# Attention operand buffers are allocated before preparation, and the first causal load and the fill of ones move into the classification phase

A Trainium2 kernel in raw Bass, reviewed for correctness before it was run.

## The reference

~~~python
import numpy as np
import jax
import jax.numpy as jnp
def _softmax(x, axis=-1):
    return jax.nn.softmax(x, axis=axis)
def _gelu(x):
    return jax.nn.gelu(x, approximate=True)
def _silu(x):
    return jax.nn.silu(x)
def _sigmoid(x):
    return jax.nn.sigmoid(x)
def _layernorm(x, axis=-1, eps=1e-05):
    m = jnp.mean(x, axis=axis, keepdims=True)
    v = jnp.var(x, axis=axis, keepdims=True)
    return (x - m) / jnp.sqrt(v + eps)
def _scatter_add(tgt, idx, src, axis=0):
    return tgt.at[idx].add(src)
def _segment_sum(src, seg, n):
    return jax.ops.segment_sum(src, seg, n)
kernel_name = 'mk_prb_d1_jaxref_r4_065ae3'
def setup_inputs(seed: int=0):
    np.random.seed(seed)
    _w = jnp.asarray
    def _L0_attn_setup():
        import jax, jax.numpy as jnp
        import numpy as np
        N_HEAD = 16
        MASK_SCALE = 10000.0
        def _shaped_attention(x, W_attn, alpha, beta, gamma):
            B, T, C = x.shape
            H = N_HEAD
            hd = C // H
            qk = jnp.einsum('btc,oc->bto', x, W_attn)
            q, k = jnp.split(qk, 2, axis=-1)
            q = q.reshape(B, T, H, hd).transpose(0, 2, 1, 3)
            k = k.reshape(B, T, H, hd).transpose(0, 2, 1, 3)
            v = x.reshape(B, T, H, hd).transpose(0, 2, 1, 3)
            scores = jnp.einsum('bhqd,bhkd->bhqk', q, k) * hd ** (-0.5)
            tril = jnp.tril(jnp.ones((T, T), dtype=bool))
            scores = jnp.where(tril, scores, -jnp.inf)
            att = jax.nn.softmax(scores, axis=-1)
            Id = jax.nn.softmax(jnp.eye(T, dtype=jnp.float32) * MASK_SCALE, axis=-1)
            MC = jax.nn.softmax(tril.astype(jnp.float32) * MASK_SCALE, axis=-1)
            shaped = beta * att + alpha * Id[None, None] - gamma * MC[None, None]
            y = jnp.einsum('bhqk,bhkd->bhqd', shaped, v)
            return y.transpose(0, 2, 1, 3).reshape(B, T, C)
        key = jax.random.key(seed)
        k1, k2 = jax.random.split(key)
        B, T, C = (2, 512, 256)
        x = jax.random.normal(k1, (B, T, C), dtype=jnp.float32)
        W_attn = jax.random.normal(k2, (2 * C, C), dtype=jnp.float32) * 0.02
        alpha = jnp.array(1.0, dtype=jnp.float32)
        beta = jnp.array(0.1, dtype=jnp.float32)
        gamma = jnp.array(0.1, dtype=jnp.float32)
        return {'x': x, 'W_attn': W_attn, 'alpha': alpha, 'beta': beta, 'gamma': gamma}
    _L0_attn_in = _L0_attn_setup()
    def _L0_ffn_setup():
        import jax, jax.numpy as jnp
        import numpy as np
        B, N, C, H, REG = (1, 2309, 256, 16, 5)
        D = C // H
        key = jax.random.key(seed)
        k0, k1, k2, k3 = jax.random.split(key, 4)
        x = jax.random.normal(k0, (B, N, C), dtype=jnp.float32)
        g_info = jax.random.normal(k1, (12, 2, C), dtype=jnp.float32)
        W_qkv = jax.random.normal(k2, (C, 3 * C), dtype=jnp.float32) * 0.02
        W_proj = jax.random.normal(k3, (C, C), dtype=jnp.float32) * 0.02
        b_proj = jnp.zeros((C,), dtype=jnp.float32)
        return {'x': x, 'g_info': g_info, 'W_qkv': W_qkv, 'W_proj': W_proj, 'b_proj': b_proj}
    _L0_ffn_in = _L0_ffn_setup()
    _d = {'L0_attn_x': _L0_attn_in['x'], 'L0_attn_W_attn': _L0_attn_in['W_attn'], 'L0_attn_alpha': _L0_attn_in['alpha'], 'L0_attn_beta': _L0_attn_in['beta'], 'L0_attn_gamma': _L0_attn_in['gamma'], 'L0_ffn_g_info': _L0_ffn_in['g_info'], 'L0_ffn_W_qkv': _L0_ffn_in['W_qkv'], 'L0_ffn_W_proj': _L0_ffn_in['W_proj'], 'L0_ffn_b_proj': _L0_ffn_in['b_proj']}
    _x0 = _d['L0_attn_x']
    _d['L0_attn_x'] = jax.random.normal(jax.random.fold_in(jax.random.key(seed), 1), (4, 2048, 256), dtype=_x0.dtype)
    del _x0
    return _d
def reference(L0_attn_x, L0_attn_W_attn, L0_attn_alpha, L0_attn_beta, L0_attn_gamma, L0_ffn_g_info, L0_ffn_W_qkv, L0_ffn_W_proj, L0_ffn_b_proj):
    def _L0_attn_ref(x, W_attn, alpha, beta, gamma):
        import jax, jax.numpy as jnp
        import numpy as np
        N_HEAD = 16
        MASK_SCALE = 10000.0
        def _shaped_attention(x, W_attn, alpha, beta, gamma):
            B, T, C = x.shape
            H = N_HEAD
            hd = C // H
            qk = jnp.einsum('btc,oc->bto', x, W_attn)
            q, k = jnp.split(qk, 2, axis=-1)
            q = q.reshape(B, T, H, hd).transpose(0, 2, 1, 3)
            k = k.reshape(B, T, H, hd).transpose(0, 2, 1, 3)
            v = x.reshape(B, T, H, hd).transpose(0, 2, 1, 3)
            scores = jnp.einsum('bhqd,bhkd->bhqk', q, k) * hd ** (-0.5)
            tril = jnp.tril(jnp.ones((T, T), dtype=bool))
            scores = jnp.where(tril, scores, -jnp.inf)
            att = jax.nn.softmax(scores, axis=-1)
            Id = jax.nn.softmax(jnp.eye(T, dtype=jnp.float32) * MASK_SCALE, axis=-1)
            MC = jax.nn.softmax(tril.astype(jnp.float32) * MASK_SCALE, axis=-1)
            shaped = beta * att + alpha * Id[None, None] - gamma * MC[None, None]
            y = jnp.einsum('bhqk,bhkd->bhqd', shaped, v)
            return y.transpose(0, 2, 1, 3).reshape(B, T, C)
        return _shaped_attention(x, W_attn, alpha, beta, gamma)
    def _L0_ffn_ref(x, g_info, W_qkv, W_proj, b_proj):
        import jax, jax.numpy as jnp
        import numpy as np
        B, N, C, H, REG = (1, 2309, 256, 16, 5)
        D = C // H
        Bx, Nx, Cx = x.shape
        scale = D ** (-0.5)
        qkv = (x @ W_qkv).reshape(Bx, Nx, 3, H, D)
        q, k, v = (qkv[:, :, 0], qkv[:, :, 1], qkv[:, :, 2])
        g_layer = g_info[0].reshape(-1, H, D)
        q_g = g_layer[0]
        q_pure = q[:, REG:]
        q_n = q_pure / jnp.linalg.norm(q_pure, axis=-1, keepdims=True)
        qg_n = q_g / jnp.linalg.norm(q_g, axis=-1, keepdims=True)
        sim = (qg_n[None, None] * q_n).sum(-1).mean(-1)
        sim = (sim - sim.min()) / (sim.max() - sim.min())
        pos = sim > 0.9
        logits = jnp.einsum('bqhd,bkhd->bhqk', q * scale, k)
        def masked_attn(tok_mask):
            key_mask = jnp.concatenate([jnp.ones((Bx, REG), bool), tok_mask], axis=1)
            l = jnp.where(key_mask[:, None, None, :], logits, -jnp.inf)
            a = jax.nn.softmax(l, axis=-1)
            return jnp.einsum('bhqk,bkhd->bqhd', a, v)
        x_pos = masked_attn(pos)
        x_neg = masked_attn(~pos)
        reg_out = (x_pos[:, :REG] + x_neg[:, :REG]) * 0.5
        tok_out = jnp.where(pos[:, :, None, None], x_pos[:, REG:], x_neg[:, REG:])
        out = jnp.concatenate([reg_out, tok_out], axis=1).reshape(Bx, Nx, Cx)
        return out @ W_proj + b_proj
    x = L0_attn_x
    xn = _layernorm(x, axis=-1)
    x = x + _L0_attn_ref(xn, L0_attn_W_attn, L0_attn_alpha, L0_attn_beta, L0_attn_gamma) + _L0_ffn_ref(xn, L0_ffn_g_info, L0_ffn_W_qkv, L0_ffn_W_proj, L0_ffn_b_proj)
    return x
_drawn_inputs = setup_inputs
def setup_inputs(seed=0):
    import zlib
    import numpy as np
    out = dict(_drawn_inputs(seed))
    spreads = {'L0_ffn_b_proj': (0.0, 0.411)}
    factors = {'L0_attn_W_attn': 29.972, 'L0_ffn_g_info': 8.0, 'L0_ffn_W_qkv': 8.0, 'L0_ffn_W_proj': 8.0}
    for name, (base, spread) in spreads.items():
        noise = np.random.default_rng([zlib.crc32(name.encode()), seed]).standard_normal(out[name].shape)
        drawn = base * np.exp(spread * noise) if base else spread * noise
        out[name] = jnp.asarray(drawn.astype(out[name].dtype))
    for name, factor in factors.items():
        out[name] = (out[name] * factor).astype(out[name].dtype)
    return out
~~~

## The kernel before

This version passed the check below.

Parts that the change does not touch are left out, as marked.

~~~python
from contextlib import ExitStack
import numpy as np
import concourse.bass as bass
from concourse import mybir
F32 = mybir.dt.float32
BF16 = mybir.dt.bfloat16
ALU = mybir.AluOpType
ACT = mybir.ActivationFunctionType
AX = mybir.AxisListType
P = 128
B, T, C = 4, 2048, 256
H = 16
D = C // H
REG = 5
HG = 4
GROUPS = B * H // HG
GPB = H // HG
QB = 512
QBLOCKS = T // QB
KTILES = T // P
CHUNKS = B * QBLOCKS
KC = C // P
VW = D + 1
SPLIT_ROWS = 6 * D
Q_PART = (0, 0, 1, 0, 1, 2)
K_PART = (0, 1, 0, 2, 1, 0)
SCALE = float(D) ** -0.5
MASKED = -(2.0 ** 40)
EPS = 1e-5
LAG = 2
PRING = 4
MAX_AHEAD = 96
REG_UNIT = -1
CAUSAL, CLASS = 0, 1
def wait_apart(engine, sem, value, passed):
    engine.wait_ge(sem, value)
    engine.sem_inc(passed, 1)
def attend_plan():
    units, steps, last_step = [], [], {}
    for half in (CAUSAL, CLASS):
        for i in list(range(QBLOCKS)) + ([] if half == CAUSAL else [REG_UNIT]):
            units.append((half, i))
            n = 1 if i == REG_UNIT else (4 * (i + 1) if half == CAUSAL else KTILES)
            for j in range(n):
                steps.append((len(units) - 1, half, i, j))
            last_step[len(steps) - 1] = len(units) - 1
    return units, steps, last_step
def max_stream():
    out = []
    for half in (CAUSAL, CLASS):
        for i in range(QBLOCKS):
            blocks = [(h, t, kb) for h in range(HG) for t in range(4)
                      for kb in range((i + 1) if half == CAUSAL else QBLOCKS)]
            out += [(half, i, *blk, n == len(blocks) - 1) for n, blk in enumerate(blocks)]
    return out
def max_share(steps, stream, pos):
    if steps[pos][2] == REG_UNIT:
        return []
    per_step = len(stream) // sum(i != REG_UNIT for _, _, i, _ in steps)
    return [stream[n % len(stream)] for n in range(MAX_AHEAD + per_step * pos, MAX_AHEAD + per_step * (pos + 1))]
def attend(nc, sems, parts, values, masks, reg_rows, base, y_f, y_reg, const):
    tag = "att"
    units, steps, last_step = attend_plan()
    stream = max_stream()
    NSTEP, NUNIT = len(steps), len(units)
    MAIN = sum(i != REG_UNIT for _, i in units)
    MROW = (SPLIT_ROWS, SPLIT_ROWS + 2)
    KMAX, KEXP = MROW, (SPLIT_ROWS + 2, SPLIT_ROWS + 4)
    lead_blocks = stream[:MAX_AHEAD]
    LEAD_UNITS = sum(last for *_, last in lead_blocks)
    LEAD = MAX_AHEAD + LEAD_UNITS
    BODY = len(stream) + MAIN + NUNIT + QBLOCKS + 1
    assert BODY % 3 == 0
    LOADS = (6 * 2 + 1, 6 * 2 + 1 + 8 + 6 + 1)
    M_STEPS = 2
    LEAD_STEPS = LEAD_UNITS * M_STEPS
    BODY_STEPS = MAIN * M_STEPS + M_STEPS + NUNIT
    ROWS_DMA = 16 * 2 * HG
    def share(pos):
        return max_share(steps, stream, pos)
    with ExitStack() as ctx:
        def sb(name, shape, dt):
            return ctx.enter_context(nc.sbuf_tensor(f"{tag}_{name}", shape, dt))
        def ps(name, shape, dt):
            return ctx.enter_context(nc.psum_tensor(f"{tag}_{name}", shape, dt))
        def sem(name):
            return sems.enter_context(nc.semaphore(f"{tag}_{name}"))
        kt = [sb(f"kt{p}", [SPLIT_ROWS + 4, HG, T], BF16) for p in range(2)]
        qt = [sb(f"qt{p}", [SPLIT_ROWS + 4, HG, T], BF16) for p in range(2)]
        qr = sb("qr", [SPLIT_ROWS + 4, HG, 32], BF16)
        vt = [sb(f"vt{p}", [P, KTILES, HG, VW], F32) for p in range(2)]
        prob = sb("prob", [P, PRING, HG, QB], F32)
        o_sb = sb("o_sb", [P, 3, QB], F32)
        y_sb = sb("y_sb", [P, NUNIT, 4 * HG, D], F32)
        part_max = sb("part_max", [P, 16, QBLOCKS], F32)
        minus_max = sb("minus_max", [P, 16], F32)
        high_max = sb("high_max", [P, 16], BF16)
        packed = sb("packed", [P, 2, 16], F32)
        turned = sb("turned", [32, P], BF16)
        reg_part = sb("reg_part", [P, QBLOCKS], F32)
        reg_minus = sb("reg_minus", [P, 1], F32)
        reg_high = sb("reg_high", [P, 1], BF16)
        reg_packed = sb("reg_packed", [P, 2], F32)
        reg_turned = sb("reg_turned", [2, P], BF16)
        inv = sb("inv", [P, 2, 16], F32)
        small = [ps(f"small{s}", [P, QB], F32) for s in range(3)]
        score = ps("score", [P, 2, 2, QB], F32)
        o_ps = ps("o_ps", [P, QB], F32)
        loaded = [sem(f"loaded{p}") for p in range(2)]
        ones_set = sem("ones_set")
        cleared = sem("cleared")
        item_made = sem("item_made")
        item_used = sem("item_used")
        step_done = sem("step_done")
        max_packed = sem("max_packed")
        reg_max_packed = sem("reg_max_packed")
        rows_in = sem("rows_in")
        reg_rows_in = sem("reg_rows_in")
        score_made = sem("score_made")
# ... lines 120 to 126 left out
        passed_pool = sem("passed_pool")
        block = ctx.enter_context(nc.Block())
        def reg_lead(pos):
            return pos < NSTEP and steps[pos][1:] == (CLASS, 0, 1)
        def packed_before(pos):
            done = [(half, i) for half, i, *_, last in share(pos - 1) if last] if 0 < pos <= NSTEP else []
            return done[0] if done else None
        @block.sync
        def _(sp):
            def load(n, par):
                q_parts, k_parts = parts[2 * par], parts[2 * par + 1]
                rows = bass.ds(n * HG * D, HG * D)
                for r in range(6):
                    for dst, part in ((kt[par], k_parts[K_PART[r]]), (qt[par], q_parts[Q_PART[r]])):
                        sp.dma_start(dst[r * D:(r + 1) * D, :, :],
                                     part[rows, :].rearrange("(h d) t -> d h t", d=D)).then_inc(loaded[par], 16)
                    if par == CLASS:
                        sp.dma_start(qr[r * D:(r + 1) * D, :, :],
                                     q_parts[Q_PART[r]][rows, 0:32].rearrange("(h d) t -> d h t", d=D))\
                          .then_inc(loaded[par], 16)
                sp.dma_start(vt[par][:, :, :, :].rearrange("p k h e -> p (k h e)"),
                             values[par][bass.ds(n, 1)].rearrange("o p x -> (o p) x")).then_inc(loaded[par], 16)
                if par == CLASS:
                    for h in range(HG):
                        b = n // 4
                        sp.dma_start(kt[par][SPLIT_ROWS:SPLIT_ROWS + 2, h, :],
                                     masks[0:2, bass.ds(b, 1), :].rearrange("k o t -> k (o t)"))\
                          .then_inc(loaded[par], 16)
                        sp.dma_start(qt[par][SPLIT_ROWS:SPLIT_ROWS + 2, h, :],
                                     masks[2:4, bass.ds(b, 1), :].rearrange("k o t -> k (o t)"))\
                          .then_inc(loaded[par], 16)
                    sp.dma_start(qr[SPLIT_ROWS:SPLIT_ROWS + 2, :, :].rearrange("r h q -> r (h q)"),
                                 reg_rows).then_inc(loaded[par], 16)
            def store_rows(par, i, used):
                sp.wait_ge(item_used, used)
                for r in range(2):
                    for h in range(HG):
                        sp.dma_start(qt[par][MROW[par] + r:MROW[par] + r + 1, h, i * QB:(i + 1) * QB],
                                     turned[16 * r + 4 * h:16 * r + 4 * h + 4, :]).then_inc(rows_in, 16)
            load(0, CAUSAL)
            sp.wait_ge(ones_set, 2)
            k = 0
            for half, i, *_, last in lead_blocks:
                k += 1
                if last:
                    k += 1
                    store_rows(half, i, k)
            with sp.Fori(0, GROUPS) as it:
                k = 0
                for pos in range(NSTEP + LAG + 2):
                    if pos < NSTEP:
                        u, half, i, j = steps[pos]
                        if i == 1 and j == 0:
                            wait_apart(sp, pv_done, it * NSTEP + pos, passed_sp)
                            load((it + half) % GROUPS, 1 - half)
                        k += len(share(pos))
                        if reg_lead(pos):
                            k += QBLOCKS
                        if reg_lead(pos - 1):
                            k += 1
                            wait_apart(sp, item_used, it * BODY + (LEAD + k), passed_sp)
                            sp.dma_start(qr[SPLIT_ROWS + 2:SPLIT_ROWS + 4, :, :]
                                         .rearrange("r h q -> r (h q)"),
                                         reg_turned[:, :]).then_inc(reg_rows_in, 16)
                    if pos - LAG - 1 in last_step:
                        u = last_step[pos - LAG - 1]
                        half, i = units[u]
                        k += 1
                        if half == CLASS:
                            wait_apart(sp, item_used, it * BODY + (LEAD + k), passed_sp)
                            if i == REG_UNIT:
                                dst, src = y_reg[bass.ds(it, 1)], y_sb[0:8, u, 0:HG, :]
                            else:
                                dst, src = y_f[bass.ds(it, 1), i], y_sb[:, u, :, :]
                            sp.dma_start(dst.rearrange("o p x -> (o p) x"), src.rearrange("p a d -> p (a d)"))\
                              .then_inc(y_stored[i], 16)
                    if packed_before(pos):
                        k += 1
                        store_rows(*packed_before(pos), it * BODY + (LEAD + k))
            for stored in y_stored:
                sp.wait_ge(stored, 16 * (GROUPS + 1))
            sp.wait_ge(added, 16 * QBLOCKS * GROUPS)
            sp.wait_ge(rows_in, ROWS_DMA * (LEAD_UNITS + GROUPS * MAIN))
        @block.gpsimd
        def _(pool):
            for p in range(2):
                nc.gpsimd.memset(kt[p][SPLIT_ROWS:SPLIT_ROWS + 4, :, :], 1.0).then_inc(ones_set, 1)
            by_group = base.rearrange("(b i) p t (g e) -> i g b p t e", i=QBLOCKS, g=GPB)
            with pool.Fori(0, GROUPS) as it:
                k = 0
                for pos in range(NSTEP + LAG + 2):
                    k += len(share(pos)) if pos < NSTEP else 0
                    k += QBLOCKS * reg_lead(pos) + reg_lead(pos - 1)
                    if pos - LAG - 1 in last_step:
                        u = last_step[pos - LAG - 1]
                        half, i = units[u]
                        k += 1
                        if half == CAUSAL:
                            wait_apart(pool, item_used, it * BODY + (LEAD + k), passed_pool)
                            b, g = it // GPB, it % GPB
                            pool.dma_start(by_group[i][bass.ds(g, 1), bass.ds(b, 1)]
                                           .rearrange("g b p t e -> (g b p) t e"),
                                           y_sb[:, u, :, :].rearrange("p (t h) d -> p t (h d)", h=HG),
                                           accum_op=ALU.add).then_inc(added, 16)
                            wait_apart(pool, added, it * (16 * QBLOCKS) + 16 * (i + 1), added_free)
                    if packed_before(pos):
                        k += 1
        @block.tensor
        def _(pe):
            ident = const["ident"]
            def slot(k):
                return small[(k - LEAD) % 3]
            def max_item(par, i, h, t, kb, k, free):
                if free is not None:
                    pe.wait_ge(item_used, free)
                diag = par == CAUSAL and kb == i
                w = P * (t + 1) if diag else QB
                lhs = qt[par][0:KMAX[par], h, i * QB + t * P:i * QB + (t + 1) * P]
                mm = nc.tensor.matmul(slot(k)[:, 0:w], lhs, kt[par][0:KMAX[par], h, kb * QB:kb * QB + w],
                                      start=True, stop=not diag)
                if diag:
                    mm = nc.tensor.matmul(slot(k)[:, w - P:w], const["ident_bf"][:, :], const["mask_max"][:, :],
                                          start=False, stop=True)
                mm.then_inc(item_made, 1)
            def turn_max(k, packs, free):
                pe.wait_ge(max_packed, packs)
                pe.wait_ge(item_used, free)
                nc.tensor.transpose(slot(k)[0:32, 0:P], packed[:, :, :].rearrange("p r a -> p (r a)"),
                                    ident[:, :]).then_inc(item_made, 1)
            pe.wait_ge(ones_set, 2)
            pe.wait_ge(cleared, 1)
            pe.wait_ge(loaded[CAUSAL], 16 * LOADS[CAUSAL])
            k = 0
            for half, i, h, t, kb, last in lead_blocks:
                max_item(half, i, h, t, kb, k, k - 2 if k >= 3 else None)
                k += 1
                if last:
                    turn_max(k, i + 1, k - 2)
                    k += 1
            with pe.Fori(0, GROUPS) as it:
                k, e, main, turns = 0, 0, 0, 0
                for pos in range(NSTEP + LAG + 2):
                    if pos < NSTEP:
                        u, half, i, j = steps[pos]
                        if i == REG_UNIT:
                            pe.wait_ge(reg_rows_in, it * 16 + 16)
                            for two in range(2):
                                pe.wait_ge(exp_done, it * (2 * NSTEP) + (e - 1))
                                for j8 in range(8):
                                    for h in range(HG):
                                        jj = 8 * two + j8
                                        mm = nc.tensor.matmul(
                                            score[:, e % 2, 0, (j8 * HG + h) * 8:(j8 * HG + h) * 8 + 8],
                                            kt[half][0:KEXP[half], h, jj * P:(jj + 1) * P], qr[0:KEXP[half], h, 0:8],
                                            start=True, stop=True)
                                mm.then_inc(score_made, 1)
                                e += 1
                        else:
# ... lines 285 to 288 left out
                            if blocks[-1][0] != half and (j == 0 or share(pos - 1)[-1][0] == half):
                                pe.wait_ge(loaded[1 - half], it * (16 * LOADS[1 - half]) + 16 * LOADS[1 - half] * (1 + half))
                            lo = P * (j - 4 * i) if half == CAUSAL and j >= 4 * i else 0
                            for two in range(2):
                                if e >= 2:
                                    pe.wait_ge(exp_done, it * (2 * NSTEP) + (e - 1))
                                for hh in range(2):
                                    h = 2 * two + hh
                                    diag = half == CAUSAL and j >= 4 * i
                                    mm = nc.tensor.matmul(score[:, e % 2, hh, lo:QB],
                                                          kt[half][0:KEXP[half], h, j * P:(j + 1) * P],
                                                          qt[half][0:KEXP[half], h, i * QB + lo:(i + 1) * QB],
                                                          start=True, stop=not diag)
                                    if diag:
# ... lines 303 to 391 left out
        def _(dve):
# ... lines 393 to 401 left out
            def pack(parts_ap, minus, high, out_ap, reduced, step, packed_sem):
# ... lines 403 to 408 left out
                nc.vector.tensor_tensor(out_ap[1], minus, high, ALU.subtract).then_inc(packed_sem, 1)
            def turned_out(k, made, rows):
                dve.wait_ge(item_made, made)
                if rows is not None:
                    dve.wait_ge(rows_in, rows)
                nc.vector.tensor_copy(turned[:, :], small[(k - LEAD) % 3][0:32, 0:P]).then_inc(item_used, 1)
            def pack_unit(half, i, reduced, step):
# ... lines 416 to 425 left out
            with dve.Fori(0, GROUPS) as it:
                k, c, turns = 0, 0, 0
                for pos in range(NSTEP + LAG + 2):
# ... lines 429 to 449 left out
                    if pos - LAG - 1 in last_step:
# ... lines 451 to 454 left out
                        o = small[k % 3][0:rows, 0:32 * heads].rearrange("p (a e) -> p a e", e=32)
                        nc.vector.reciprocal(inv[0:rows, u % 2, 0:heads], o[:, :, D]).then_inc(step_done, 1)
                        c += 1
                        dve.wait_ge(step_done, it * BODY_STEPS + (LEAD_STEPS + c))
# ... lines 459 to 484 left out
def constants(nc, sems, sb, w_attn, alpha, beta, gamma, g_info, w_qkv, w_proj, b_proj):
# ... lines 486 to 497 left out
    with ExitStack() as ctx:
        w_rows = ctx.enter_context(nc.sbuf_tensor("w_rows", [P, 4, C], F32))
        sq = ctx.enter_context(nc.sbuf_tensor("sq", [P, H, D], F32))
        n2 = ctx.enter_context(nc.sbuf_tensor("n2", [P, H], F32))
        y = ctx.enter_context(nc.sbuf_tensor("y", [P, H], F32))
        t = ctx.enter_context(nc.sbuf_tensor("t", [P, H], F32))
        turned = ctx.enter_context(nc.psum_tensor("turned_w", [P, KC, 2 * C], F32))
        w_g = ctx.enter_context(nc.sbuf_tensor("w_g", [P, KC, H, D], F32))
        w_in = sems.enter_context(nc.semaphore("const_w_in"))
        rows_in = sems.enter_context(nc.semaphore("const_rows_in"))
        filled = sems.enter_context(nc.semaphore("const_filled"))
        shaped = sems.enter_context(nc.semaphore("const_shaped"))
        w_turned = sems.enter_context(nc.semaphore("const_w_turned"))
        rooted = sems.enter_context(nc.semaphore("const_rooted"))
        done = sems.enter_context(nc.semaphore("const_steps"))
# ... lines 513 to 524 left out
        @block.gpsimd
        def _(pool):
            for name, value in (("ident", 0.0), ("ident_bf", 0.0), ("mask_max", 0.0), ("mask_exp", 0.0),
                                ("upto", 1.0), ("ones", 1.0), ("head_ones", 1.0)):
                nc.gpsimd.memset(c[name][:, :], value).then_inc(filled, 1)
            pool.wait_ge(filled, 7)
            for name, sign, op, fill in (("ident", 1, ALU.not_equal, 1.0), ("ident_bf", 1, ALU.not_equal, 1.0),
                                         ("mask_max", 1, ALU.is_ge, MASKED), ("mask_exp", -1, ALU.is_ge, MASKED),
# ... lines 533 to 535 left out
            nc.gpsimd.affine_select(out=c["head_ones"][:, :], in_=c["head_ones"][:, :], compare_op=ALU.is_ge,
                                    fill=0.0, base=0, pattern=[[-D, P // D]], channel_multiplier=1)\
              .then_inc(shaped, 1)
            pool.wait_ge(shaped, 6)
            nc.gpsimd.affine_select(out=c["head_ones"][:, :], in_=c["head_ones"][:, :], compare_op=ALU.is_ge,
                                    fill=0.0, base=D - 1, pattern=[[D, P // D]], channel_multiplier=-1)\
# ... lines 542 to 585 left out
def prepare(nc, sems, x, parts, values, base_out, sims, const):
    MT = 8
    CLASS_Q = 4
    ORDER = (4, 5, 6, 7, 0, 1, 2, 3)
    VS = C + 2 * H
    with ExitStack() as ctx:
        def sb(name, shape, dt=F32):
            return ctx.enter_context(nc.sbuf_tensor(f"prep_{name}", shape, dt))
        def ps(name, shape):
            return ctx.enter_context(nc.psum_tensor(f"prep_{name}", shape, F32))
        def sem(name):
            return sems.enter_context(nc.semaphore(f"prep_{name}"))
# ... lines 598 to 649 left out
        def _(sp):
            for p in range(2):
                sp.dma_start(xs[:, p, :, :], x_v[p]).then_inc(x_in[p], 16)
            with sp.Fori(0, B) as b:
                for c in range(4):
# ... lines 655 to 664 left out
                    sp.dma_start(base_out[bass.ds(G, 1)].rearrange("o p t e -> (o p) t e"),
                                 base[:, par, :, :]).then_inc(base_stored[par], 16)
                    wait_apart(sp, v_a_made, b * 16 + (4 * c + 4), passed_sp)
                    wait_apart(sp, v_copied, b * 16 + (4 * c + 4 + 4), passed_sp)
# ... lines 669 to 721 left out
        def _(act):
# ... lines 723 to 728 left out
            with act.Fori(0, B) as b:
                for c in range(4):
# ... lines 731 to 734 left out
                    for s in range(MT):
# ... lines 736 to 740 left out
                        if s < 4:
                            if s == 0:
                                act.wait_ge(v_out[par], b * 64 + 32 * (c // 2 + 1))
                                act.wait_ge(xn_made, G + 1)
                                if c == 0:
                                    act.wait_ge(ones_set, 2)
                            nc.scalar.copy(v_a[:, par, :, s, :, 0:D],
                                           xn[:, par, s, :].rearrange("p (g h d) -> p g h d", g=GPB, d=D))\
# ... lines 749 to 757 left out
        @block.gpsimd
        def _(pool):
            pool.sem_inc(low_made, 2)
            pool.sem_inc(v_made, 4)
            for v in (v_a, v_f):
                nc.gpsimd.memset(v[:, :, :, :, :, :], 1.0).then_inc(ones_set, 1)
            nc.gpsimd.memset(acc[:, 0, 0, :], 0.0).then_inc(acc_step, 1)
            pool.wait_ge(ones_set, 2)
            with pool.Fori(0, B) as b:
                for c in range(4):
                    par, G = c % 2, b * 4 + c
                    pool.wait_ge(xn_made, G + 1)
                    for t in range(4):
                        wait_apart(pool, acc_step, b * 16 + (4 * c + t + 1), passed_pool)
                        if t < 3 or c < 3:
                            nxt = acc[:, par, t + 1, :] if t < 3 else acc[:, 1 - par, 0, :]
                            nc.gpsimd.tensor_tensor(nxt, acc[:, par, t, :], xn[:, par, t, :], ALU.add)\
                              .then_inc(acc_step, 1)
                        else:
                            nc.gpsimd.memset(acc[:, 0, 0, :], 0.0).then_inc(acc_step, 1)
                    pool.wait_ge(base_stored[par], b * 32 + 16 * (c // 2 + 1))
                    nc.gpsimd.tensor_tensor(base[:, par, :, :], xs[:, par, :, :],
                                            const["bias"][:, :].unsqueeze(1).broadcast_to([P, 4, C]), ALU.add)\
                      .then_inc(base_begun, 1)
                    pool.wait_ge(base_begun, G + 1)
                    pool.sem_inc(x_free, 1)
                    for s in range(MT):
                        pool.wait_ge(mid_made, b * (4 * MT) + (MT * c + s + 1))
                        nc.gpsimd.tensor_tensor(split[:, s % 4, 2, :], rest[:, s % 2, :], split[:, s % 4, 1, :],
                                                ALU.subtract).then_inc(low_made, 1)
        @block.vector
        def _(dve):
# ... lines 790 to 796 left out
            STAT = 9
# ... lines 798 to 819 left out
            with dve.Fori(0, B) as b:
                for c in range(4):
                    par, G = c % 2, b * 4 + c
                    for s, m in enumerate(ORDER):
# ... lines 824 to 838 left out
                        if s == 2:
                            dve.wait_ge(base_begun, G + 1)
                            nc.vector.scalar_tensor_tensor(base[:, par, :, :].rearrange("p t e -> p (t e)"),
                                                           xn[:, par, :, :].rearrange("p t e -> p (t e)"),
                                                           const["alpha"][:, :],
                                                           base[:, par, :, :].rearrange("p t e -> p (t e)"),
                                                           ALU.mult, ALU.add).then_inc(base_step, 1)
                        if s in (3, 5):
# ... lines 847 to 849 left out
                            for t in range(2 * two, 2 * two + 2):
                                nc.vector.scalar_tensor_tensor(
                                    base[:, par, t, :], p_mean[:, two, t % 2, :],
                                    const["share"][:, 4 * c + t:4 * c + t + 1],
                                    base[:, par, t, :], ALU.mult, ALU.add).then_inc(base_step, 1)
                            dve.wait_ge(base_step, b * 20 + (5 * c + 2 * two + 3))
                            dve.sem_inc(mean_used, 1)
                        if s == 4:
                            variance(1 - par, b * 32 + 16 * ((c + 1) // 2 + 1), b * (4 * 7) + 7 * (c + 1))
                        if s == 5:
                            norm(1 - par, G + 1, b * (4 * 7) + 7 * (c + 1))
def classify(nc, sems, sims, masks, reg_rows, const):
    NT = B * KTILES
    dots, norms = [sims[:, :, :, k, :].rearrange("p c t h -> p (c t) h") for k in range(2)]
    with ExitStack() as ctx:
        def sb(name, shape, dt=F32):
            return ctx.enter_context(nc.sbuf_tensor(f"class_{name}", shape, dt))
        root = sb("root", [P, NT, H])
        newton = sb("newton", [P, NT, H])
        sim = sb("sim", [P, NT])
        edge = sb("edge", [P, 2, NT])
# ... lines 871 to 873 left out
        pos = sb("pos", [P, NT])
        rows = sb("rows", [P, 4, NT])
        rows_t = sb("rows_t", [P, 2, P], BF16)
        reg = sb("reg", [2, P], BF16)
        p_rows = ctx.enter_context(nc.psum_tensor("p_rows", [P, 2, P], F32))
        rooted = sems.enter_context(nc.semaphore("class_rooted"))
        step = sems.enter_context(nc.semaphore("class_step"))
        ends_made = sems.enter_context(nc.semaphore("class_ends_made"))
        ends_shared = sems.enter_context(nc.semaphore("class_ends_shared"))
        rows_made = sems.enter_context(nc.semaphore("class_rows_made"))
        rows_turned = sems.enter_context(nc.semaphore("class_rows_turned"))
        rows_ready = sems.enter_context(nc.semaphore("class_rows_ready"))
        stored = sems.enter_context(nc.semaphore("class_stored"))
        block = ctx.enter_context(nc.Block())
        @block.scalar
        def _(act):
            nc.scalar.activation(root[:, :, :], norms, ACT.Sqrt).then_inc(rooted, 1)
        @block.gpsimd
        def _(pool):
            pool.wait_ge(ends_made, 1)
            nc.gpsimd.partition_all_reduce(both[:, :], ends[:, :], P, bass.bass_isa.ReduceOp.max)\
              .then_inc(ends_shared, 1)
        @block.tensor
        def _(pe):
            pe.wait_ge(rows_made, 1)
            for a in range(2):
                mm = nc.tensor.transpose(p_rows[:, a, :], rows[:, 2 * a:2 * a + 2, :].rearrange("p k t -> p (k t)"),
                                         const["ident"][:, :])
            mm.then_inc(rows_turned, 1)
        @block.sync
        def _(sp):
            sp.wait_ge(rows_ready, 1)
            for k in range(4):
                sp.dma_start(masks[k].rearrange("b (t x) -> (b t) x", x=P),
                             rows_t[64 * (k % 2):64 * (k % 2) + 64, k // 2, :]).then_inc(stored, 16)
            sp.dma_start(reg_rows, reg[:, :]).then_inc(stored, 16)
            sp.wait_ge(stored, 16 * 5)
        @block.vector
        def _(dve):
            count = [0]
            def link(ins):
                ins.then_inc(step, 1)
                count[0] += 1
                dve.wait_ge(step, count[0])
            link(nc.vector.memset(reg[:, :], 0.0))
            link(nc.vector.memset(reg[0:1, :], MASKED))
            dve.wait_ge(rooted, 1)
# ... lines 921 to 927 left out
            link(nc.vector.tensor_scalar(edge[:, 1, :], sim[:, :], -1.0, None, ALU.mult))
            link(nc.vector.memset(edge[0:REG, :, 0:NT:KTILES], -3e38))
            nc.vector.tensor_reduce(ends[:, :], edge[:, :, :], AX.X, ALU.max).then_inc(ends_made, 1)
            dve.wait_ge(ends_shared, 1)
# ... lines 932 to 934 left out
            link(nc.vector.tensor_scalar(pos[:, :], sim[:, :], 0.9, None, ALU.is_gt))
            nc.vector.tensor_copy(rows[:, 0, :], pos[:, :])
            link(nc.vector.tensor_scalar(rows[:, 1, :], pos[:, :], -1.0, 1.0, ALU.mult, ALU.add))
            link(nc.vector.memset(rows[0:REG, 0:2, 0:NT:KTILES], 0.0))
            link(nc.vector.memset(pos[0:REG, 0:NT:KTILES], 1.0))
            nc.vector.tensor_scalar(rows[:, 2, :], pos[:, :], -MASKED, MASKED, ALU.mult, ALU.add)
            nc.vector.tensor_scalar(rows[:, 3, :], pos[:, :], MASKED, None, ALU.mult).then_inc(rows_made, 1)
            dve.wait_ge(rows_turned, 1)
            nc.vector.tensor_copy(rows_t[:, :, :], p_rows[:, :, :]).then_inc(rows_ready, 1)
def finish(nc, sems, base_in, y_f, y_reg, out, const):
    CAME = 16 * (1 + GPB)
    BUFS = QBLOCKS
    AHEAD = BUFS - 1
    with ExitStack() as ctx:
        def sb(name, shape):
            return ctx.enter_context(nc.sbuf_tensor(f"fin_{name}", shape, F32))
        def sem(name):
            return sems.enter_context(nc.semaphore(f"fin_{name}"))
        yf = sb("yf", [P, BUFS, 4, GPB, HG * D])
        yr = sb("yr", [8, B, GPB, HG * D])
        base = sb("base", [P, BUFS, 4, C])
        yt = sb("yt", [P, 2, KC, QB])
        res = sb("res", [P, BUFS, 4, C])
        p_turn = ctx.enter_context(nc.psum_tensor("fin_turn", [P, 2, KC, QB], F32))
        p_out = ctx.enter_context(nc.psum_tensor("fin_out", [P, 2, 2, C], F32))
# ... lines 960 to 971 left out
        def _(sp):
            def load(n, par, b, c):
                for g in range(GPB):
                    sp.dma_start(yf[:, par, :, g, :], y_f[bass.ds(b * GPB + g, 1), c]
# ... lines 976 to 982 left out
            with sp.Fori(0, B) as b:
                for c in range(4):
                    G = b * 4 + c
# ... lines 986 to 994 left out
        def _(pe):
            with pe.Fori(0, B) as b:
                for c in range(4):
# ... lines 998 to 1007 left out
                    for two in range(2):
                        pe.wait_ge(summed, b * 8 + (2 * c + two + 1))
                        for t in range(2 * two, 2 * two + 2):
                            for k in range(KC):
                                mm = nc.tensor.matmul(p_out[:, two, t % 2, :], yt[:, c % 2, k, t * P:(t + 1) * P],
                                                      const["w_p"][:, k, :], start=(k == 0), stop=(k == KC - 1))
                        mm.then_inc(made, 1)
        @block.scalar
# ... lines 1016 to 1022 left out
        def _(dve):
# ... lines 1024 to 1027 left out
            with dve.Fori(0, B) as b:
                for c in range(4):
                    if c == 0:
                        dve.wait_ge(came[c], b * CAME + CAME)
                        nc.vector.tensor_tensor(yf[0:REG, c, 0, :, :], yf[0:REG, c, 0, :, :],
                                                yr[0:REG, bass.ds(b, 1), :, :].rearrange("r o g x -> r (o g) x"),
                                                ALU.add).then_inc(reg_step, 1)
                        dve.wait_ge(reg_step, b * 2 + 1)
# ... lines 1036 to 1038 left out
                    for two in range(2):
                        dve.wait_ge(made, b * 8 + (2 * c + two + 1))
                        nc.vector.tensor_tensor(res[:, c, 2 * two:2 * two + 2, :], p_out[:, two, :, :],
                                                base[:, c, 2 * two:2 * two + 2, :], ALU.add).then_inc(summed, 1)
def build(nc, x, w_attn, alpha, beta, gamma, g_info, w_qkv, w_proj, b_proj, out):
    def dram(name, shape, dt=F32):
        return nc.dram_tensor(name, shape, dt, kind="Internal").ap()
    parts = dram("parts", (4, 3, B * C, T), BF16)
    values = dram("values", (2, GROUPS, P, KTILES * HG * VW))
    base = dram("base", (CHUNKS, P, 4, C))
    masks = dram("masks", (4, B, T), BF16)
    reg_rows = dram("reg_rows", (2, P), BF16)
    y_f = dram("y_f", (GROUPS, QBLOCKS, P, 4 * HG * D))
    y_reg = dram("y_reg", (GROUPS, 8, HG * D))
    with ExitStack() as ctx:
        def sb(name, shape, dt):
            return ctx.enter_context(nc.sbuf_tensor(name, shape, dt))
        const = constants(nc, ctx, sb, w_attn, alpha, beta, gamma, g_info, w_qkv, w_proj, b_proj)
        with ExitStack() as early:
            sims = early.enter_context(nc.sbuf_tensor("sims", [P, CHUNKS, 4, 2, H], F32))
            prepare(nc, ctx, x, parts, values, base, sims, const)
            classify(nc, ctx, sims, masks, reg_rows, const)
        attend(nc, ctx, parts, values, masks, reg_rows, base, y_f, y_reg, const)
        finish(nc, ctx, base, y_f, y_reg, out, const)
_INS = ["L0_attn_x", "L0_attn_W_attn", "L0_attn_alpha", "L0_attn_beta", "L0_attn_gamma", "L0_ffn_g_info",
        "L0_ffn_W_qkv", "L0_ffn_W_proj", "L0_ffn_b_proj"]
def kernel(**inputs):
    import concourse.bacc as _bacc
    from concourse.bass_utils import run_bass_kernel_spmd as _run
    nc = _bacc.Bacc("TRN2", target_bir_lowering=False, num_devices=1)
    arrays, args = {}, []
    for name in _INS:
        a = np.ascontiguousarray(inputs[name])
        arrays[f"in_{name}"] = a
        args.append(nc.dram_tensor(f"in_{name}", a.shape, mybir.dt.from_np(a.dtype), kind="ExternalInput").ap())
    out = nc.dram_tensor("out_0", (B, T, C), F32, kind="ExternalOutput").ap()
    build(nc, *args, out)
    return _run(nc, [arrays], core_ids=[0]).results[0]["out_0"]
~~~

## The change

The change hides the first causal operand load behind the classification phase. `operands` allocates `kt`, `qt`, `qr`, `vt` and their semaphores ahead of `prepare`, so their addresses are free while `classify` runs. `load` becomes a module-level function: `classify` calls it once on the sync queue for group 0 and fills the rows of ones on Pool, and `attend` keeps only the prefetches inside its loop. `classify` ends by waiting for both the fill and the load, so `attend` starts with its operands in place.

~~~diff
--- before.py
+++ after.py
@@ -31,8 +31,9 @@
 PRING = 4
 MAX_AHEAD = 96
 REG_UNIT = -1
 CAUSAL, CLASS = 0, 1
+LOADS = (6 * 2 + 1, 6 * 2 + 1 + 8 + 6 + 1)
 def wait_apart(engine, sem, value, passed):
     engine.wait_ge(sem, value)
     engine.sem_inc(passed, 1)
 def attend_plan():
@@ -57,9 +58,45 @@
     if steps[pos][2] == REG_UNIT:
         return []
     per_step = len(stream) // sum(i != REG_UNIT for _, _, i, _ in steps)
     return [stream[n % len(stream)] for n in range(MAX_AHEAD + per_step * pos, MAX_AHEAD + per_step * (pos + 1))]
-def attend(nc, sems, parts, values, masks, reg_rows, base, y_f, y_reg, const):
+def load(sp, ops, n, par, parts, values, masks, reg_rows):
+    kt, qt, qr, vt, loaded = (ops[name] for name in ("kt", "qt", "qr", "vt", "loaded"))
+    q_parts, k_parts = parts[2 * par], parts[2 * par + 1]
+    rows = bass.ds(n * HG * D, HG * D)
+    for r in range(6):
+        for dst, part in ((kt[par], k_parts[K_PART[r]]), (qt[par], q_parts[Q_PART[r]])):
+            sp.dma_start(dst[r * D:(r + 1) * D, :, :],
+                         part[rows, :].rearrange("(h d) t -> d h t", d=D)).then_inc(loaded[par], 16)
+        if par == CLASS:
+            sp.dma_start(qr[r * D:(r + 1) * D, :, :],
+                         q_parts[Q_PART[r]][rows, 0:32].rearrange("(h d) t -> d h t", d=D))\
+              .then_inc(loaded[par], 16)
+    sp.dma_start(vt[par][:, :, :, :].rearrange("p k h e -> p (k h e)"),
+                 values[par][bass.ds(n, 1)].rearrange("o p x -> (o p) x")).then_inc(loaded[par], 16)
+    if par == CLASS:
+        for h in range(HG):
+            b = n // 4
+            sp.dma_start(kt[par][SPLIT_ROWS:SPLIT_ROWS + 2, h, :],
+                         masks[0:2, bass.ds(b, 1), :].rearrange("k o t -> k (o t)"))\
+              .then_inc(loaded[par], 16)
+            sp.dma_start(qt[par][SPLIT_ROWS:SPLIT_ROWS + 2, h, :],
+                         masks[2:4, bass.ds(b, 1), :].rearrange("k o t -> k (o t)"))\
+              .then_inc(loaded[par], 16)
+        sp.dma_start(qr[SPLIT_ROWS:SPLIT_ROWS + 2, :, :].rearrange("r h q -> r (h q)"),
+                     reg_rows).then_inc(loaded[par], 16)
+def operands(nc, ctx):
+    def sb(name, shape, dt=BF16):
+        return ctx.enter_context(nc.sbuf_tensor(f"ops_{name}", shape, dt))
+    return {
+        "kt": [sb(f"kt{p}", [SPLIT_ROWS + 4, HG, T]) for p in range(2)],
+        "qt": [sb(f"qt{p}", [SPLIT_ROWS + 4, HG, T]) for p in range(2)],
+        "qr": sb("qr", [SPLIT_ROWS + 4, HG, 32]),
+        "vt": [sb(f"vt{p}", [P, KTILES, HG, VW], F32) for p in range(2)],
+        "loaded": [ctx.enter_context(nc.semaphore(f"ops_loaded{p}")) for p in range(2)],
+        "ones_set": ctx.enter_context(nc.semaphore("ops_ones_set")),
+    }
+def attend(nc, sems, ops, parts, values, masks, reg_rows, base, y_f, y_reg, const):
     tag = "att"
     units, steps, last_step = attend_plan()
     stream = max_stream()
     NSTEP, NUNIT = len(steps), len(units)
@@ -70,9 +107,8 @@
     LEAD_UNITS = sum(last for *_, last in lead_blocks)
     LEAD = MAX_AHEAD + LEAD_UNITS
     BODY = len(stream) + MAIN + NUNIT + QBLOCKS + 1
     assert BODY % 3 == 0
-    LOADS = (6 * 2 + 1, 6 * 2 + 1 + 8 + 6 + 1)
     M_STEPS = 2
     LEAD_STEPS = LEAD_UNITS * M_STEPS
     BODY_STEPS = MAIN * M_STEPS + M_STEPS + NUNIT
     ROWS_DMA = 16 * 2 * HG
@@ -84,12 +120,9 @@
         def ps(name, shape, dt):
             return ctx.enter_context(nc.psum_tensor(f"{tag}_{name}", shape, dt))
         def sem(name):
             return sems.enter_context(nc.semaphore(f"{tag}_{name}"))
-        kt = [sb(f"kt{p}", [SPLIT_ROWS + 4, HG, T], BF16) for p in range(2)]
-        qt = [sb(f"qt{p}", [SPLIT_ROWS + 4, HG, T], BF16) for p in range(2)]
-        qr = sb("qr", [SPLIT_ROWS + 4, HG, 32], BF16)
-        vt = [sb(f"vt{p}", [P, KTILES, HG, VW], F32) for p in range(2)]
+        kt, qt, qr, vt, loaded = (ops[name] for name in ("kt", "qt", "qr", "vt", "loaded"))
         prob = sb("prob", [P, PRING, HG, QB], F32)
         o_sb = sb("o_sb", [P, 3, QB], F32)
         y_sb = sb("y_sb", [P, NUNIT, 4 * HG, D], F32)
         part_max = sb("part_max", [P, 16, QBLOCKS], F32)
@@ -105,10 +138,8 @@
         inv = sb("inv", [P, 2, 16], F32)
         small = [ps(f"small{s}", [P, QB], F32) for s in range(3)]
         score = ps("score", [P, 2, 2, QB], F32)
         o_ps = ps("o_ps", [P, QB], F32)
-        loaded = [sem(f"loaded{p}") for p in range(2)]
-        ones_set = sem("ones_set")
         cleared = sem("cleared")
         item_made = sem("item_made")
         item_used = sem("item_used")
         step_done = sem("step_done")
@@ -132,40 +163,14 @@
             done = [(half, i) for half, i, *_, last in share(pos - 1) if last] if 0 < pos <= NSTEP else []
             return done[0] if done else None
         @block.sync
         def _(sp):
-            def load(n, par):
-                q_parts, k_parts = parts[2 * par], parts[2 * par + 1]
-                rows = bass.ds(n * HG * D, HG * D)
-                for r in range(6):
-                    for dst, part in ((kt[par], k_parts[K_PART[r]]), (qt[par], q_parts[Q_PART[r]])):
-                        sp.dma_start(dst[r * D:(r + 1) * D, :, :],
-                                     part[rows, :].rearrange("(h d) t -> d h t", d=D)).then_inc(loaded[par], 16)
-                    if par == CLASS:
-                        sp.dma_start(qr[r * D:(r + 1) * D, :, :],
-                                     q_parts[Q_PART[r]][rows, 0:32].rearrange("(h d) t -> d h t", d=D))\
-                          .then_inc(loaded[par], 16)
-                sp.dma_start(vt[par][:, :, :, :].rearrange("p k h e -> p (k h e)"),
-                             values[par][bass.ds(n, 1)].rearrange("o p x -> (o p) x")).then_inc(loaded[par], 16)
-                if par == CLASS:
-                    for h in range(HG):
-                        b = n // 4
-                        sp.dma_start(kt[par][SPLIT_ROWS:SPLIT_ROWS + 2, h, :],
-                                     masks[0:2, bass.ds(b, 1), :].rearrange("k o t -> k (o t)"))\
-                          .then_inc(loaded[par], 16)
-                        sp.dma_start(qt[par][SPLIT_ROWS:SPLIT_ROWS + 2, h, :],
-                                     masks[2:4, bass.ds(b, 1), :].rearrange("k o t -> k (o t)"))\
-                          .then_inc(loaded[par], 16)
-                    sp.dma_start(qr[SPLIT_ROWS:SPLIT_ROWS + 2, :, :].rearrange("r h q -> r (h q)"),
-                                 reg_rows).then_inc(loaded[par], 16)
             def store_rows(par, i, used):
                 sp.wait_ge(item_used, used)
                 for r in range(2):
                     for h in range(HG):
                         sp.dma_start(qt[par][MROW[par] + r:MROW[par] + r + 1, h, i * QB:(i + 1) * QB],
                                      turned[16 * r + 4 * h:16 * r + 4 * h + 4, :]).then_inc(rows_in, 16)
-            load(0, CAUSAL)
-            sp.wait_ge(ones_set, 2)
             k = 0
             for half, i, *_, last in lead_blocks:
                 k += 1
                 if last:
@@ -177,9 +182,9 @@
                     if pos < NSTEP:
                         u, half, i, j = steps[pos]
                         if i == 1 and j == 0:
                             wait_apart(sp, pv_done, it * NSTEP + pos, passed_sp)
-                            load((it + half) % GROUPS, 1 - half)
+                            load(sp, ops, (it + half) % GROUPS, 1 - half, parts, values, masks, reg_rows)
                         k += len(share(pos))
                         if reg_lead(pos):
                             k += QBLOCKS
                         if reg_lead(pos - 1):
@@ -208,10 +213,8 @@
             sp.wait_ge(added, 16 * QBLOCKS * GROUPS)
             sp.wait_ge(rows_in, ROWS_DMA * (LEAD_UNITS + GROUPS * MAIN))
         @block.gpsimd
         def _(pool):
-            for p in range(2):
-                nc.gpsimd.memset(kt[p][SPLIT_ROWS:SPLIT_ROWS + 4, :, :], 1.0).then_inc(ones_set, 1)
             by_group = base.rearrange("(b i) p t (g e) -> i g b p t e", i=QBLOCKS, g=GPB)
             with pool.Fori(0, GROUPS) as it:
                 k = 0
                 for pos in range(NSTEP + LAG + 2):
@@ -252,9 +255,8 @@
                 pe.wait_ge(max_packed, packs)
                 pe.wait_ge(item_used, free)
                 nc.tensor.transpose(slot(k)[0:32, 0:P], packed[:, :, :].rearrange("p r a -> p (r a)"),
                                     ident[:, :]).then_inc(item_made, 1)
-            pe.wait_ge(ones_set, 2)
             pe.wait_ge(cleared, 1)
             pe.wait_ge(loaded[CAUSAL], 16 * LOADS[CAUSAL])
             k = 0
             for half, i, h, t, kb, last in lead_blocks:
@@ -857,9 +859,9 @@
                         if s == 4:
                             variance(1 - par, b * 32 + 16 * ((c + 1) // 2 + 1), b * (4 * 7) + 7 * (c + 1))
                         if s == 5:
                             norm(1 - par, G + 1, b * (4 * 7) + 7 * (c + 1))
-def classify(nc, sems, sims, masks, reg_rows, const):
+def classify(nc, sems, sims, masks, reg_rows, ops, parts, values, const):
     NT = B * KTILES
     dots, norms = [sims[:, :, :, k, :].rearrange("p c t h -> p (c t) h") for k in range(2)]
     with ExitStack() as ctx:
         def sb(name, shape, dt=F32):
@@ -889,8 +891,11 @@
         def _(act):
             nc.scalar.activation(root[:, :, :], norms, ACT.Sqrt).then_inc(rooted, 1)
         @block.gpsimd
         def _(pool):
+            for kt in ops["kt"]:
+                nc.gpsimd.memset(kt[SPLIT_ROWS:SPLIT_ROWS + 4, :, :], 1.0).then_inc(ops["ones_set"], 1)
+            pool.wait_ge(ops["ones_set"], 2)
             pool.wait_ge(ends_made, 1)
             nc.gpsimd.partition_all_reduce(both[:, :], ends[:, :], P, bass.bass_isa.ReduceOp.max)\
               .then_inc(ends_shared, 1)
         @block.tensor
@@ -901,14 +906,17 @@
                                          const["ident"][:, :])
             mm.then_inc(rows_turned, 1)
         @block.sync
         def _(sp):
+            load(sp, ops, 0, CAUSAL, parts, values, masks, reg_rows)
             sp.wait_ge(rows_ready, 1)
             for k in range(4):
                 sp.dma_start(masks[k].rearrange("b (t x) -> (b t) x", x=P),
                              rows_t[64 * (k % 2):64 * (k % 2) + 64, k // 2, :]).then_inc(stored, 16)
             sp.dma_start(reg_rows, reg[:, :]).then_inc(stored, 16)
             sp.wait_ge(stored, 16 * 5)
+            sp.wait_ge(ops["ones_set"], 2)
+            sp.wait_ge(ops["loaded"][CAUSAL], 16 * LOADS[CAUSAL])
         @block.vector
         def _(dve):
             count = [0]
             def link(ins):
@@ -1053,13 +1061,14 @@
     with ExitStack() as ctx:
         def sb(name, shape, dt):
             return ctx.enter_context(nc.sbuf_tensor(name, shape, dt))
         const = constants(nc, ctx, sb, w_attn, alpha, beta, gamma, g_info, w_qkv, w_proj, b_proj)
+        ops = operands(nc, ctx)
         with ExitStack() as early:
             sims = early.enter_context(nc.sbuf_tensor("sims", [P, CHUNKS, 4, 2, H], F32))
             prepare(nc, ctx, x, parts, values, base, sims, const)
-            classify(nc, ctx, sims, masks, reg_rows, const)
-        attend(nc, ctx, parts, values, masks, reg_rows, base, y_f, y_reg, const)
+            classify(nc, ctx, sims, masks, reg_rows, ops, parts, values, const)
+        attend(nc, ctx, ops, parts, values, masks, reg_rows, base, y_f, y_reg, const)
         finish(nc, ctx, base, y_f, y_reg, out, const)
 _INS = ["L0_attn_x", "L0_attn_W_attn", "L0_attn_alpha", "L0_attn_beta", "L0_attn_gamma", "L0_ffn_g_info",
         "L0_ffn_W_qkv", "L0_ffn_W_proj", "L0_ffn_b_proj"]
 def kernel(**inputs):
~~~

## The check

The check is the build for the chip, then a run in the instruction-level simulator with its race detector on. The run must end, and the outputs must be finite and agree with the reference within bounds. The ways it can end:

A. it passes
B. a data race: two accesses to the same memory (SBUF, PSUM or DRAM) that nothing orders, a PSUM bank conflict among them
C. a semaphore race: a wait that different increments can meet, or an increment or clear that is not ordered with a wait and can change what the wait sees
D. deadlock or hang: instructions wait on each other for ever, whether the build finds the cycle, the simulator stops, or the run times out
E. NaN or inf turns up in an output or on the way
F. wrong values: finite, but they differ from the reference by more than the check allows
G. a read of memory that was never written or still holds another tile's data, or an access out of bounds
H. the build refuses the kernel: no space, an operand or instruction that the hardware rules do not allow, or a check of the builder such as low-precision accumulation
I. the chip stops the program with an error

## The review, before the run

**SBUF space (least trust).** The operands now live beside `prepare` and `finish`.
- Per partition, each `kt` and `qt` is 4·2048·2 = 16384 bytes, so the four take 65536. `qr` is 256. Each `vt` is 16·4·17·4 = 4352, so two take 8704. The total is 74496 bytes.
- `sims` adds 8192.
- Of `prepare`, the indexed uses imply `xs`, `xn`, `acc` and `base` at 8192 each, `split` 12288, `rest` 4096, and `v_a` plus `v_f` 17408. A transposed `xn` of about 8192 is likely, which makes roughly 75 to 90 KB.
- The constants look like 16 to 20 KB.
- The peak is therefore about 175 to 193 KB, against about 208 KiB usable (212992 bytes) by the Trainium skill's SBUF page. The allocation list of `prepare` is not shown, so some risk stays.
- `finish` needs about 61 KB beside the 74.5 KB, which fits. `attend` holds the same set as before. PSUM allocations do not change.

**DRAM reads moved earlier.** `load(sp, ops, 0, CAUSAL, ...)` in `classify` reads `parts[0]`, `parts[1]` and `values[0]`, all written by DMAs of `prepare`. The old `classify` had no wait on those stores, yet the old `attend` read them safely. The stores must therefore be drained inside `prepare`, and the block boundary carries the order. The causal branch does not touch `masks` or `reg_rows`, which `classify` is still producing; the class branch first runs inside the loop of `attend`.

**Block boundary as an order.** ACT in `classify` reads `norms` with no wait, and `attend` reads `const["ident"]` with none. The version that passed already relies on the boundary between blocks.

**`kt` rows 96–99.** Pool writes them in `classify` and waits on itself with `pool.wait_ge(ops["ones_set"], 2)`; sync waits for the same 2 at the end of its block. The concurrent load writes partitions 0–95 of `kt[0]`, so the two are disjoint. The later class load of mask rows 96–97, and the PE reads of `KEXP` rows, come a block later. Dropping the two old waits in `attend` therefore loses no order.

**`loaded` counts.** A causal load is 12 + 1 = 13 DMAs, or 208. Sync waits for `16 * LOADS[CAUSAL]` in `classify`, and PE still waits for 208 in `attend`. The next increments of `loaded[CAUSAL]` come after `wait_apart(sp, pv_done, ...)`, which follows the PE wait. The totals per trip and the factor `(1 + half)` are unchanged. `ones_set` receives exactly two increments, both from Pool, so no other pair can meet the wait.

**Deadlock.** Sync issues the loads without blocking, then waits for `rows_ready`. DVE needs `ends_shared` from Pool, and Pool needs only its own memsets and `ends_made`. DVE needs `rows_turned` from PE, which needs only `rows_made`. There is no cycle.

**New aliasing.** The operands overlay only the released scratch of `constants`, and are first written in `classify`. `prob`, `o_sb`, `y_sb` and the small buffers of `attend` now overlay `sims`, `prepare` and `classify`, whose blocks have ended. `finish` now overlays `prob` and `y_sb`. The DMAs that read `y_sb` are drained by the waits on `y_stored` and `added`, and those that read `turned` by the wait on `rows_in`. PE consumes `reg_rows_in`, which covers `reg_turned`.

**Uninitialised reads.** The shift could expose an old read of stale bytes, but every shown buffer is written over the region that is read. The rows of `qt` above 96 still come from `store_rows` or the masks.

**Names and shapes.** `LOADS` is global, and `attend` unpacks `kt, qt, qr, vt, loaded`. `ones_set` is removed with both of its visible waits; an untouched hidden line that used it would fail the build, but neither ACT nor DVE has a reason to wait for it. `load` inside `finish` is a local function and does not clash. The slices, dtypes and DMA patterns are copied verbatim.

**Numerics.** The arithmetic is unchanged.

Chances: A 89%, B 3%, C 1%, D 1%, E 1%, F 1%, G 1%, H 3%, I 0%.

Forecast: A

## The result

The version passed the check.

## Why

No earlier try and no run with a part left out is shown, so the pass says the whole change holds. Which line carries each place is read from the code.

**DRAM stores against the earlier load.** `load(sp, ops, 0, CAUSAL, ...)` now runs at the start of sync's block in `classify` and reads `parts[0]`, `parts[1]` and `values[0]`, which `prepare` stores. No shown line of `classify` waits for those stores in either version. The old load, a phase later, was accepted with the detector on, so the order most likely lies in the left-out lines of `prepare` and the end of its block. Sharing a queue would not supply it: the Trainium skill's page on DMA says two DMAs on one queue are unordered until the first one's completion semaphore is full.

Calling `load` with `CLASS` here would have read `masks` and `reg_rows` before sync's own stores in the same block. That is a read of memory that was never written (not run).

**The count of `loaded[CAUSAL]`.** A causal load is 6·2 + 1 = 13 DMAs, hence 208. Nothing else raises the semaphore before `sp.wait_ge(ops["loaded"][CAUSAL], 16 * LOADS[CAUSAL])`, so 208 is the full sum and no subset can meet it. PE waits for 208 again in `attend`. In the loop the threshold is `it * (16 * LOADS[1 - half]) + 16 * LOADS[1 - half] * (1 + half)`. For the causal set this is 416 on the first trip: the first load plus one prefetch.

Had the old `load(0, CAUSAL)` stayed in `attend` as well, 416 could be reached before that prefetch, and PE could read operands still being replaced (not run).

**The rows of ones.** Pool's memset writes partitions 96–99 of both `kt` tiles, while the first load writes 0–95 of `kt[0]` and `qt[0]`, so they are disjoint. The class load later overwrites rows 96–97 of `kt[1]` with the masks. Sync issues that load after its own `sp.wait_ge(ops["ones_set"], 2)`, so this write order does not need the block boundary. PE lost its explicit wait. For `kt[1]`, its wait on `loaded[1 - half]` covers class loads that sync issued after its own wait on `ones_set`. For `kt[0]`, whose rows 96–97 the score matmuls read, the chain Pool `ends_shared`, DVE `rows_made`, PE in `classify` covers the memset, and so does the end of the `classify` block.

**Lifetimes.** `ops = operands(nc, ctx)` allocates in the outer stack, before `early`. The 74496 bytes per partition therefore stay reserved through `prepare`, `classify`, `attend` and `finish`. Allocated inside `early`, they would have been freed before `attend`, whose `prob` or `y_sb` could then share their bytes (not run). The build accepted the larger peak; its exact size is not shown.

**Liveness in `classify`.** The load has no wait before it. The chain runs DVE `ends_made`, Pool `ends_shared`, DVE `rows_made`, PE `rows_turned`, DVE `rows_ready`, sync. Pool's only new wait is on its own two memsets. Sync's two new waits come last and depend only on that load and those memsets.

The evidence does not settle how close SBUF came to full, or where exactly `prepare` drains its stores.

## On a chip

The pass does not show how much of the 13-DMA load is hidden behind `classify` on a chip, nor that real DMA timing agrees with the simulator's order. The first point rests on nothing shown; for the second, the code waits for the full sum of 208 before any operand of that load is used, while the drain of the load's DRAM sources lies in lines not shown.

## The review in hindsight

The forecast was right. The deciding step was the DRAM argument: the passing version read the same stores with no shown wait in `classify`, so an order most likely exists by the end of `prepare`, and a load one phase earlier is then still behind it. That is a good inference because the detector judges order and not elapsed time, but not a proof: the left-out DVE lines of `classify` could have held the wait.

The counts (13 DMAs, 208, two increments of `ones_set`) and the disjoint partitions closed the other places.

Two points could have been sharper. The mask overwrite of `kt[1]` was credited to coming "a block later", although sync's own wait on `ones_set`, which the same paragraph names, orders it directly. And "`finish` now overlays `prob` and `y_sb`" assumes a placement by the allocator that no shown line confirms; the drains it names, and for `prob` the end of the block, make it harmless either way as far as the shown lines go.

## What to carry to other kernels

When a load is hoisted into an earlier phase, check at least three things: that its DRAM sources are drained by then, that its destination's allocation spans every phase in between, and that the hoisted call replaces the old one so later cumulative thresholds still count the same increments. When several DMAs share a semaphore, wait for the full sum of the group, since an intermediate value does not say which bytes landed, and check that no increment of a later group can stand in for one of the group's in meeting that wait. When a consumer's wait moves to an earlier block, name what now orders that consumer: its own engine's earlier wait, a chain through another engine's semaphore, or only the block's end.
